# A change to a kernel

A Trainium2 kernel in raw Bass. Each change is traced through the code before it is run; then its result is given, and at the end why.

## The inputs

From the reference program:

~~~python
kernel_name = 'mk_perceiver_d2_seqx_r4_a836a7'
~~~

The reference program's inputs, by name, type and shape:

~~~text
x: float32 [4, 256, 256]
ctx_1024: float32 [4, 4096, 256]
mask_1x1xSxS2_fk1: float32 [1, 1, 256, 4096]
L0_xattn_wq: float32 [256, 256]
L0_xattn_bq: float32 [256]
L0_xattn_wk: float32 [256, 256]
L0_xattn_bk: float32 [256]
L0_xattn_wv: float32 [256, 256]
L0_xattn_bv: float32 [256]
L0_xattn_wo: float32 [256, 256]
L0_xattn_bo: float32 [256]
L0_attn_Wqk: float32 [256, 256]
L0_attn_Wv: float32 [256, 256]
L0_attn_Wo: float32 [256, 256]
L0_attn_tau: float32 [16, 1, 1]
L0_ffn_Wg: float32 [256, 8]
L0_ffn_W_in: float32 [8, 256, 1024]
L0_ffn_W_out: float32 [8, 512, 256]
L1_xattn_Wq: float32 [256, 512]
L1_xattn_Wk: float32 [256, 512]
L1_xattn_Wv: float32 [256, 512]
L1_xattn_Wo: float32 [512, 256]
L1_xattn_bo: float32 [256]
L1_attn_norm_w: float32 [256]
L1_attn_Wq: float32 [256, 256]
L1_attn_Wk: float32 [256, 128]
L1_attn_Wv: float32 [256, 128]
L1_attn_Wo: float32 [256, 256]
L1_attn_gate: float32 []
L1_attn_log_temperature: float32 []
L1_ffn_w1: float32 [1024, 256]
L1_ffn_b1: float32 [1024]
L1_ffn_w2: float32 [256, 1024]
L1_ffn_b2: float32 [256]
~~~

## The kernel

This version passes the check below. Parts that the changes do not touch are left out, as marked.

~~~python
from contextlib import ExitStack, contextmanager
import concourse.bass as bass
from concourse import mybir
F32 = mybir.dt.float32
BF16 = mybir.dt.bfloat16
U32 = mybir.dt.uint32
ALU = mybir.AluOpType
ACT = mybir.ActivationFunctionType
AX = mybir.AxisListType
P = 128
D = 256
KT = D // P
B = 4
S = 256
QT = S // P
N = B * S
NT = N // P
S2 = 4096
CH = 512
TPC = CH // P
PAIRS = S2 // CH // 2
UNITS = 16
NEG = -1.0e30
LOWEST = -3.0e38
MAGIC = 12582912.0
class Ctx:
    def __init__(self, nc):
        self.nc = nc
        self.stack = None
        self.held = []
    def sem(self, name):
        self.held.append(self.stack.enter_context(self.nc.semaphore(name)))
        return self.held[-1]
    @contextmanager
    def stage(self):
        with ExitStack() as self.stack:
            yield
            with self.nc.Block() as block:
                @block.gpsimd
                def _(pool):
                    for held in self.held:
                        pool.sem_clear(held)
            self.held = []
def constants(c, ident, identb, ones, x_in, x_rows, tag):
    nc = c.nc
    cleared, made, copied = c.sem(tag + "cleared"), c.sem(tag + "made"), c.sem(tag + "copied")
    with nc.Block() as block:
        @block.gpsimd
        def _(pool):
            pool.memset(ident[:], 0.0).then_inc(cleared, 1)
            pool.memset(ones[:], 1.0).then_inc(cleared, 1)
            pool.wait_ge(cleared, 2)
            pool.affine_select(out=ident[:], in_=ident[:], compare_op=ALU.not_equal, fill=1.0, base=0,
                               pattern=[[-1, P]], channel_multiplier=1).then_inc(made, 1)
            pool.wait_ge(made, 1)
            pool.tensor_copy(identb[:], ident[:]).then_inc(made, 1)
        @block.sync
        def _(sp):
            sp.dma_start(x_rows.ap(), x_in.rearrange("b s d -> (b s) d")).then_inc(copied, 16)
            sp.wait_ge(copied, 16)
def layer_norm(c, x_rows, xn, xnT, ident, tag):
# ... lines 62 to 64 left out
    with ExitStack() as s:
        x = s.enter_context(nc.sbuf_tensor(tag + "x", [P, NT, D], F32))
        st = s.enter_context(nc.sbuf_tensor(tag + "st", [P, NT, 6], F32))
        mv = s.enter_context(nc.sbuf_tensor(tag + "mv", [P, NT, 2], F32))
        var = s.enter_context(nc.sbuf_tensor(tag + "var", [P, NT], F32))
        std = s.enter_context(nc.sbuf_tensor(tag + "std", [P, NT], F32))
        r = s.enter_context(nc.sbuf_tensor(tag + "r", [P, 5, NT], F32))
        ps = [s.enter_context(nc.psum_tensor(f"{tag}ps{i}", [P, 512], F32)) for i in range(8)]
        block = s.enter_context(nc.Block())
        @block.sync
        def _(sp):
            sp.dma_start(x[:], x_rows.ap().rearrange("(t p) d -> p t d", p=P)).then_inc(x_loaded, 16)
        @block.vector
        def _(dve):
# ... lines 79 to 101 left out
        def _(pe):
            for t in range(NT):
                pe.wait_ge(normed, t + 1)
                for k in range(KT):
                    mm = pe.transpose(ps[t][:, k * P:(k + 1) * P], xn[:, t, k * P:(k + 1) * P], ident[:])
                mm.then_inc(turned, 1)
        @block.scalar
        def _(act):
            act.wait_ge(stats, 2 * NT + 1)
            act.activation(std[:], var[:], ACT.Sqrt).then_inc(root, 1)
            for t in range(NT):
                act.wait_ge(turned, t + 1)
                act.activation(xnT[:, :, t * P:(t + 1) * P],
                               ps[t][:, 0:D].rearrange("p (k n) -> p k n", k=KT), ACT.Copy).then_inc(kept, 1)
            act.wait_ge(kept, NT)
def split_queries(c, xnT, w_q, b_q, scale, HD, qs, tag):
    nc = c.nc
    G = HD // P
    w_loaded, q_ready, q_cut, q_left, q_stored = (c.sem(tag + n) for n in
                                                  ("w_loaded", "q_ready", "q_cut", "q_left", "q_stored"))
    with ExitStack() as s:
        w = s.enter_context(nc.sbuf_tensor(tag + "w", [P, KT, HD], F32))
        bias = s.enter_context(nc.sbuf_tensor(tag + "bias", [P, G], F32))
        q = s.enter_context(nc.sbuf_tensor(tag + "q", [P, G, N], F32))
        rest = s.enter_context(nc.sbuf_tensor(tag + "rest", [P, G, N], F32))
        parts = s.enter_context(nc.sbuf_tensor(tag + "parts", [P, 3, G, N], BF16))
        ps = [s.enter_context(nc.psum_tensor(f"{tag}ps{i}", [P, 512], F32)) for i in range(8)]
# ... lines 129 to 132 left out
        def _(sp):
            sp.dma_start(w[:], w_q.rearrange("(k p) n -> p k n", p=P)).then_inc(w_loaded, 16)
            if b_q is not None:
                sp.dma_start(bias[:], b_q.rearrange("(g p) -> p g", p=P),
                             allow_slow_non_contiguous=True).then_inc(w_loaded, 16)
            for i, part_of in enumerate((1, 3, 4)):
                sp.wait_ge(q_cut, part_of * G)
                sp.dma_start(qs.ap()[i].rearrange("(g p) n -> p g n", p=P), parts[:, i]).then_inc(q_stored, 16)
            sp.wait_ge(q_stored, 48)
        @block.tensor
        def _(pe):
            pe.wait_ge(w_loaded, loads)
            for g in range(G):
                for half in range(halves):
                    for k in range(KT):
                        mm = pe.matmul(ps[(g * halves + half) % 8][:], w[:, k, g * P:(g + 1) * P],
                                       xnT[:, k, half * 512:(half + 1) * 512], start=k == 0, stop=k == KT - 1)
                    mm.then_inc(q_ready, 1)
        @block.scalar
        def _(act):
            act.wait_ge(w_loaded, loads)
            for g in range(G):
                for half in range(halves):
                    act.wait_ge(q_ready, g * halves + half + 1)
                    act.activation(q[:, g, half * 512:(half + 1) * 512], ps[(g * halves + half) % 8][:],
                                   ACT.Identity, bias=bias[:, g:g + 1] if b_q is not None else 0.0).then_inc(q_left, 1)
# ... lines 159 to 174 left out
def scale_mask(c, mask, bias_qk, bias_kq, ident, tag):
    nc = c.nc
    loaded, scaled, turned, kept, stored = (c.sem(tag + n) for n in ("loaded", "scaled", "turned", "kept", "stored"))
    KEYS = S2 // P
    with ExitStack() as s:
        m = s.enter_context(nc.sbuf_tensor(tag + "m", [P, QT, S2], F32))
        mT = s.enter_context(nc.sbuf_tensor(tag + "mT", [P, KEYS, S], F32))
        ps = [s.enter_context(nc.psum_tensor(f"{tag}ps{i}", [P, 512], F32)) for i in range(8)]
        block = s.enter_context(nc.Block())
        @block.sync
        def _(sp):
            for i in range(QT):
                sp.dma_start(m[:, i], mask[0, 0].rearrange("(i p) k -> p i k", p=P)[:, i]).then_inc(loaded, 16)
            sp.wait_ge(scaled, QT)
            sp.dma_start(bias_qk.ap().rearrange("(i p) k -> p i k", p=P), m[:]).then_inc(stored, 16)
            sp.wait_ge(kept, KEYS // 2)
            sp.dma_start(bias_kq.ap().rearrange("(t p) q -> p t q", p=P), mT[:]).then_inc(stored, 16)
            sp.wait_ge(stored, 32)
        @block.vector
        def _(dve):
            dve.wait_ge(loaded, 16 * QT)
            for i in range(QT):
                dve.tensor_scalar(m[:, i], m[:, i], -1.0e9, None, ALU.mult).then_inc(scaled, 1)
        @block.tensor
        def _(pe):
            pe.wait_ge(scaled, QT)
            for t in range(KEYS):
                if t % 2 == 0 and t >= 16:
                    pe.wait_ge(kept, t // 2 - 7)
                for i in range(QT):
                    at = (t % 2) * S + i * P
                    mm = pe.transpose(ps[t // 2 % 8][:, at:at + P], m[:, i, t * P:(t + 1) * P], ident[:])
                mm.then_inc(turned, 1)
        @block.scalar
        def _(act):
            for t in range(0, KEYS, 2):
                act.wait_ge(turned, t + 2)
                act.activation(mT[:, t:t + 2, :], ps[t // 2 % 8][:].rearrange("p (t q) -> p t q", t=2),
                               ACT.Copy).then_inc(kept, 1)
def cross_attention(c, H, ctx, w_k, b_k, w_v, qs, k_rows, v_rows, o_rows, sum_rows, bias_qk, bias_kq, short,
# ... lines 215 to 217 left out
    small = H == 16
    dh = 16 if small else 64
    HD = H * dh
    G = HD // P
    VW = dh + 1 if small else dh
    HV = H * VW
    VU = G
    TPV = TPC // VU
    UM = H * QT
    SETS = H * TPC // 4
    HS = 4 if small else 2
    TS = 4 // HS
    SLOT_K, SLOT_Q = (0, 0, 1, 1, 0, 2), (0, 1, 0, 1, 2, 0)
    KQ = 6 * dh if small else P
    NPARTS = 3 if small else 2
    ND = 6 if small else 4
    NDQ = 6 if small else 8
    NDO = 1 if small else 2
    ONE, M0, S0 = 16, 2 * UM, 2 * SETS
    def sem(n):
        return c.sem(tag + n)
    w_loaded, ones_set, ones_put = sem("w_loaded"), sem("ones_set"), sem("ones_put")
    ctx_in, q_in, max_in, o_out, k_out = sem("ctx_in"), sem("q_in"), sem("max_in"), sem("o_out"), sem("k_out")
    bias_in, keys_in, v_out, v_in, biasT_in = ([sem(f"{n}{u}") for u in range(2)] for n in
                                               ("bias_in", "keys_in", "v_out", "v_in", "biasT_in"))
    ctx_turned, ctxT_kept = sem("ctx_turned"), sem("ctxT_kept")
    k_made, k_kept, k_half, k_rest, k_cut2, k_cut3 = (sem(n) for n in
                                                      ("k_made", "k_kept", "k_half", "k_rest", "k_cut2", "k_cut3"))
    v_made, v_kept = sem("v_made"), sem("v_kept")
    scored, reduced, folded, best_reset = sem("scored"), sem("reduced"), sem("folded"), sem("best_reset")
    negated, max_turned, max_cut = sem("negated"), sem("max_turned"), sem("max_cut")
    out_reset, set_scored, biased, probs, used = (sem(n) for n in ("out_reset", "set_scored", "biased", "probs", "used"))
    summed, sums_made, o_kept = sem("summed"), sem("sums_made"), sem("o_kept")
    LOADS = 32 if b_k is None else 48
    def choose(eng, run):
        if short is None:
            run(0)
        else:
            last_only = eng.value_load(short[0:1, 0:1], min_val=0, max_val=1)
            with eng.If(last_only == 1):
                run(PAIRS - 1)
            with eng.Else():
                run(0)
    settled = {n: sem("settled_" + n) for n in ("sp", "dve", "pe")}
    def settle(eng, n):
        eng.sem_inc(settled[n], 1)
    with ExitStack() as s:
        def sb(n, shape, dt=F32):
            return s.enter_context(nc.sbuf_tensor(tag + n, shape, dt))
        keys = sb("keys", [P, PAIRS, 2 * UNITS, CH], BF16)
        query = sb("query", [P, H if small else 3 * H, S], BF16)
        ctx_sb = sb("ctx_sb", [P, TPC, D])
# ... lines 270 to 272 left out
        v_stage = [sb(f"v_stage{u}", [P, TPV, H, VW]) for u in range(2)]
# ... lines 274 to 288 left out
        bank = [s.enter_context(nc.psum_tensor(f"{tag}bank{i}", [P, 512], F32)) for i in range(4)]
        duo = [s.enter_context(nc.psum_tensor(f"{tag}duo{i}", [P, 1024], F32)) for i in range(2)]
# ... lines 291 to 293 left out
        def _(sp):
# ... lines 295 to 309 left out
            def run(lo):
                PAIRS_RUN = PAIRS - lo
                CHUNKS = 2 * PAIRS_RUN
                with sp.Fori(0, B) as b:
                    sp.wait_ge(o_kept, b + ONE)
                    mine = bass.ds(b * S, S)
                    if small:
                        for i, part in enumerate(SLOT_Q):
                            sp.dma_start(query[i * dh:(i + 1) * dh, :, :],
                                         qs.ap()[part, :, mine].rearrange("(h d) q -> d h q", d=dh)).then_inc(q_in, 16)
                    else:
                        for part in range(2):
                            for row in (0, dh):
                                sp.dma_start(query[row:row + dh, part * H:(part + 1) * H, :],
                                             qs.ap()[part, :, mine].rearrange("(h d) q -> d h q", d=dh)).then_inc(q_in, 16)
                        for odd in range(2):
                            for top, part in ((0, 0 if odd else 2), (dh, 2 if odd else 0)):
                                sp.dma_start(query[top:top + dh, 2 * H + odd:3 * H:2, :],
                                             qs.ap()[part, :, mine].rearrange("(h o d) q -> o d h q", d=dh, o=2)[odd]
                                             ).then_inc(q_in, 16)
                    def load_ctx(p, u):
                        sp.wait_ge(ctx_turned, b * CHUNKS + (p - lo) * 2 + (u + ONE))
                        sp.dma_start(ctx_sb[:], ctx[bass.ds(b, 1), bass.ds(p * 2 * CH + u * CH, CH), :]
                                     .rearrange("b (t k) c -> k (b t) c", k=P)).then_inc(ctx_in, 16)
                    def load_bias(p, u):
                        if masked:
                            sp.wait_ge(reduced, (b * CHUNKS + (p - lo) * 2) * UM + (u * UM - UM + M0))
                            settle(sp, "sp")
                            sp.dma_start(bias[u][:], bias_qk.ap()[:, bass.ds(p * 2 * CH + u * CH, CH)]
                                         .rearrange("(i q) k -> q i k", q=P)).then_inc(bias_in[u], 16)
                    def store_chunk(p, u):
                        n = b * CHUNKS + (p - lo) * 2
                        sp.wait_ge(k_cut2, n * G + (u + 1) * G)
                        sp.wait_ge(k_cut3, n * G + (u + 1) * G)
                        if small:
                            sp.dma_start(k_rows.ap()[u].rearrange("i (g k) n -> k i g n", k=P), kparts[:]).then_inc(k_out, 16)
                            sp.wait_ge(k_out, n * 16 + (u * 16 + 16))
                            for i, part in enumerate(SLOT_K):
                                sp.dma_start(keys[i * dh:(i + 1) * dh, bass.ds(p, 1), u * UNITS:(u + 1) * UNITS, :]
                                             .rearrange("d p h n -> d (p h) n"),
                                             k_rows.ap()[u, part].rearrange("(h d) n -> d h n", d=dh)).then_inc(keys_in[u], 16)
                        else:
                            for part in range(2):
                                for odd in range(2):
                                    to, at = dh * (1 - odd), u * UNITS + 2 * odd + part
                                    sp.dma_start(keys[to:to + dh, bass.ds(p, 1), at:(u + 1) * UNITS:4, :]
                                                 .rearrange("d p h n -> d (p h) n"),
                                                 kparts[dh * odd:dh * odd + dh, part]).then_inc(keys_in[u], 16)
                        for v in range(VU):
                            sp.wait_ge(v_kept, n * VU + (u * VU + v + 1 + ONE))
                            rows = bass.ds(b * S2 + p * 2 * CH + (u * CH + v * TPV * P), TPV * P)
                            sp.dma_start(v_rows.ap()[rows, :].rearrange("(t k) c -> k t c", k=P),
                                         v_stage[v % 2][:].rearrange("p t h w -> p t (h w)")).then_inc(v_out[v % 2], 16)
                    def pair(p, last):
                        load_ctx(p, 1)
                        store_chunk(p, 0)
                        load_bias(p, 1)
                        if not last:
                            load_ctx(p + 1, 0)
                        store_chunk(p, 1)
                        if not last:
                            load_bias(p + 1, 0)
# ... lines 372 to 381 left out
                    for i in range(2):
                        sp.wait_ge(v_out[i], b * (CHUNKS * VU * 8) + (CHUNKS * VU * 8 + ONE))
                    settle(sp, "sp")
                    with sp.Fori(lo, PAIRS) as p:
                        n = b * CHUNKS + (p - lo) * 2
                        for u in range(2):
                            sp.wait_ge(used, n * SETS + (u * SETS - SETS + S0))
                            rows = bass.ds(b * S2 + p * 2 * CH + u * CH, CH)
                            sp.dma_start(value[u][:], v_rows.ap()[rows, :].rearrange("(t k) c -> k t c", k=P)).then_inc(v_in[u], 16)
                            if masked:
                                sp.dma_start(biasT[u][:], bias_kq.ap()[bass.ds(p * 2 * CH + u * CH, CH), :]
                                             .rearrange("(t k) q -> k t q", k=P)).then_inc(biasT_in[u], 16)
                    sp.wait_ge(o_kept, b + 1 + ONE)
                    sp.dma_start(o_rows.ap()[bass.ds(b, 1)].rearrange("b p n -> (b p) n"), slot[0]).then_inc(o_out, 16)
                    if not small:
                        sp.dma_start(sum_rows.ap()[bass.ds(b, 1)].rearrange("b p n -> (b p) n"), slot[1]).then_inc(o_out, 16)
            choose(sp, run)
            sp.wait_ge(o_out, B * NDO * 16)
        @block.gpsimd
        def _(pool):
            if small:
                pool.memset(work[96:128, 0:2048].bitcast(BF16), 1.0).then_inc(ones_set, 1)
                for u in range(2):
                    pool.wait_ge(ones_set, u + 1)
                    pool.memset(v_stage[u][:], 1.0).then_inc(ones_set, 1)
            else:
                pool.memset(onesb[:], 1.0).then_inc(ones_set, 1)
# ... lines 409 to 411 left out
            def run(lo):
                PAIRS_RUN = PAIRS - lo
                CHUNKS = 2 * PAIRS_RUN
                with pool.Fori(0, B) as b:
                    with pool.Fori(lo, PAIRS) as p:
                        for u in range(2):
                            m = (b * CHUNKS + (p - lo) * 2) * G + u * G
                            def third_part(g):
                                pool.wait_ge(k_cut2, m + (g + 1))
                                if not small:
                                    pool.wait_ge(k_rest, m + (g + 2 + ONE if g < G - 1 else G + ONE))
                                pool.tensor_tensor(kparts[:, NPARTS - 1, g], rest[g % 2], kparts[:, NPARTS - 2, g],
                                                   ALU.subtract).then_inc(k_cut3, 1)
                            for g in range(G):
# ... lines 426 to 428 left out
                                else:
# ... lines 430 to 436 left out
                                    pool.tensor_tensor(rest[g % 2][odd], kf[g % 2][odd],
                                                       keys[odd, bass.ds(p, 1), u * UNITS + 4 * g + 2, :].rearrange("d p n -> d (p n)"),
                                                       ALU.subtract).then_inc(k_rest, 1)
                                if g >= 1:
# ... lines 441 to 446 left out
        def _(act):
            act.sem_inc(v_kept, ONE)
            act.sem_inc(o_kept, ONE)
            if not masked:
# ... lines 451 to 455 left out
            def run(lo):
                PAIRS_RUN = PAIRS - lo
                CHUNKS = 2 * PAIRS_RUN
                with act.Fori(0, B) as b:
                    with act.Fori(lo, PAIRS) as p:
                        for u in range(2):
                            n = b * CHUNKS + (p - lo) * 2
                            def second_part(g):
                                act.wait_ge(k_rest, n * G + (u * G + g + 1 + ONE))
                                act.activation(kparts[:, NPARTS - 2, g], rest[g % 2], ACT.Copy).then_inc(k_cut2, 1)
                            act.wait_ge(ctx_turned, n + (u + 1 + ONE))
                            for k in range(KT):
                                ins = act.activation(ctxT[:, k, :], bank[k][:], ACT.Copy)
                            ins.then_inc(ctxT_kept, 1)
                            if u == 1:
                                act.wait_ge(keys_in[0], (b * PAIRS_RUN + (p - lo)) * (ND * 16) + ND * 16)
                            else:
                                act.wait_ge(keys_in[1], (b * PAIRS_RUN + (p - lo)) * (ND * 16) + ONE)
                            for g in range(G):
                                act.wait_ge(k_made, n * G + (u * G + g + 1))
                                act.wait_ge(k_rest, n * G + (u * G + g - 1 + ONE))
                                shifted = bk[:, g:g + 1] if b_k is not None else 0.0
                                act.activation(kf[g % 2], bank[2 + g % 2][:], ACT.Identity, bias=shifted)
                                if small:
                                    act.activation(kparts[:, 0, g], bank[2 + g % 2][:], ACT.Identity,
                                                   bias=shifted).then_inc(k_kept, 1)
                                else:
                                    for odd in range(2):
                                        rows = slice(odd * dh, odd * dh + dh)
                                        for slab in range(2):
                                            at = u * UNITS + 4 * g + 2 * odd + slab
                                            ins = act.activation(keys[rows, bass.ds(p, 1), at, :].rearrange("d p n -> d (p n)"),
                                                                 bank[2 + g % 2][rows, :], ACT.Copy)
                                    ins.then_inc(k_kept, 1)
                                if g >= 1:
                                    second_part(g - 1)
                            second_part(G - 1)
                            for v in range(VU):
                                act.wait_ge(v_made, n * VU + (u * VU + v + 1))
                                act.wait_ge(v_out[v % 2], n * (VU * 8) + ((u * VU // 2 + v // 2) * 16 + ONE))
                                act.activation(v_stage[v % 2][:, :, :, 0:dh],
                                               bank[v % 2][:].rearrange("p (t h w) -> p t h w", t=TPV, h=H),
                                               ACT.Copy).then_inc(v_kept, 1)
                    with act.Fori(lo, PAIRS) as p:
                        for i in range(2 * SETS):
                            m = (b * CHUNKS + (p - lo) * 2) * SETS
                            if masked:
                                act.wait_ge(biased, m + (i + 1 + S0))
                                act.activation(slot[i % 4], slot[i % 4], ACT.Exp).then_inc(probs, 1)
                            else:
                                act.wait_ge(set_scored, m + (i + 1))
                                act.wait_ge(used, m + (i - 3 + S0))
                                act.wait_ge(summed, m * TS + ((i - 3) * TS + S0))
# ... lines 509 to 521 left out
        def _(dve):
# ... lines 523 to 527 left out
            def run(lo):
                PAIRS_RUN = PAIRS - lo
                CHUNKS = 2 * PAIRS_RUN
                with dve.Fori(0, B) as b:
# ... lines 532 to 559 left out
                    dve.tensor_tensor(neg_parts[:, 2, :], neg_rest[:], neg_parts[:, 1, :], ALU.subtract).then_inc(max_cut, 1)
                    dve.wait_ge(v_kept, b * (CHUNKS * VU) + (CHUNKS * VU + ONE))
                    dve.memset(bank[0][:], 0.0)
                    ins = dve.memset(bank[1][:], 0.0)
# ... lines 564 to 591 left out
        def _(pe):
# ... lines 593 to 598 left out
            def run(lo):
                PAIRS_RUN = PAIRS - lo
                CHUNKS = 2 * PAIRS_RUN
                with pe.Fori(0, B) as b:
                    def counted(p):
                        return b * CHUNKS + (p - lo) * 2
                    def turn(p, u):
                        n = counted(p)
                        pe.wait_ge(ctx_in, n * 16 + (u * 16 + 16))
                        pe.wait_ge(v_kept, n * VU + (u * VU + ONE))
                        for k in range(KT):
                            for t in range(TPC):
                                mm = pe.transpose(bank[k][:, t * P:(t + 1) * P], ctx_sb[:, t, k * P:(k + 1) * P], ident[:])
                        mm.then_inc(ctx_turned, 1)
                    def make_keys(p, u, g):
                        n = counted(p)
                        pe.wait_ge(ctxT_kept, n + (u + 1))
                        if g >= 2:
                            pe.wait_ge(k_kept, n * G + (u * G + g - 1))
                        for k in range(KT):
                            mm = pe.matmul(bank[2 + g % 2][:], wk[:, k, g * P:(g + 1) * P], ctxT[:, k, :],
                                           start=k == 0, stop=k == KT - 1)
                        mm.then_inc(k_made, 1)
                    def make_values(p, u, v):
                        n = counted(p)
                        if v >= 2:
                            pe.wait_ge(v_kept, n * VU + (u * VU + v - 1 + ONE))
                        for t in range(TPV):
                            for k in range(KT):
                                at = (v * TPV + t) * P
                                mm = pe.matmul(bank[v % 2][:, t * HD:(t + 1) * HD], ctxT[:, k, at:at + P], wv[:, k, :],
                                               start=k == 0, stop=k == KT - 1)
                        mm.then_inc(v_made, 1)
                    def score(p, u, i):
# ... lines 633 to 638 left out
                        if small:
                            mm = pe.matmul(quad[i % 4], query[0:KQ, h, q],
                                           keys[0:KQ, bass.ds(p, 1), u * UNITS + h, :].rearrange("k p n -> k (p n)"),
                                           start=True, stop=True)
                        else:
                            for x, (tile, slab) in enumerate(((0, 0), (1, 0), (2, 1))):
                                mm = pe.matmul(quad[i % 4], query[:, tile * H + h, q],
                                               keys[:, bass.ds(p, 1), u * UNITS + 2 * h + slab, :].rearrange("k p n -> k (p n)"),
                                               start=x == 0, stop=x == 2)
                        mm.then_inc(scored, 1)
                    STEPS = "tkkvv" if small else "tkkvkvkvv"
                    GAP = 2 if small else 1
                    def make(p, u, x):
                        if x < len(STEPS):
                            g = STEPS[:x].count(STEPS[x])
                            if STEPS[x] == "t":
                                turn(p, u)
                            elif STEPS[x] == "k":
                                make_keys(p, u, g)
                            else:
                                make_values(p, u, g)
                    def score_chunk(p, u, after):
                        for i in range(UM):
                            score(p, u, i)
                            if after is not None and i % GAP == 0:
                                make(*after, i // GAP)
                    for x in range(len(STEPS)):
                        make(lo, 0, x)
                    pe.wait_ge(q_in, b * (NDQ * 16) + NDQ * 16)
# ... lines 668 to 725 left out
def project_heads(c, H, o_rows, sum_rows, b_v, w_o, b_o, x_rows, ones, tag):
    nc = c.nc
    small = H == 16
# ... lines 729 to 732 left out
    W = 4 * S
    with ExitStack() as s:
        def sb(n, shape, dt=F32):
            return s.enter_context(nc.sbuf_tensor(tag + n, shape, dt))
# ... lines 737 to 747 left out
        ps = [s.enter_context(nc.psum_tensor(f"{tag}ps{i}", [P, 512], F32)) for i in range(8)]
        block = s.enter_context(nc.Block())
        NW = 9 if small else 2
        @block.sync
        def _(sp):
            sp.dma_start(o[:], o_rows.ap().rearrange("b p n -> p b n")).then_inc(o_in, 16)
            if not small:
                sp.dma_start(sums[:], sum_rows.ap().rearrange("b p n -> p b n")).then_inc(o_in, 16)
            sp.dma_start(bo[:], b_o.rearrange("(a n) -> a n", a=1)).then_inc(w_in, 16)
            if small:
# ... lines 758 to 764 left out
            else:
                sp.dma_start(wo[:], w_o.rearrange("(g p) n -> p g n", p=P)).then_inc(w_in, 16)
            sp.dma_start(x[:], x_rows.ap().rearrange("(t p) d -> p t d", p=P)).then_inc(x_in, 16)
            sp.wait_ge(added, NT)
            sp.dma_start(x_rows.ap().rearrange("(t p) d -> p t d", p=P), x[:]).then_inc(stored, 16)
            sp.wait_ge(stored, 16)
        @block.gpsimd
        def _(pool):
            if small:
                pool.memset(wo[:], 0.0).then_inc(cleared, 1)
                pool.memset(bv[:], 0.0).then_inc(cleared, 1)
                pool.memset(pick[:], 0.0).then_inc(cleared, 1)
                pool.wait_ge(cleared, 3)
                view = pick[:].rearrange("k (j d) -> k j d", j=4)
                pool.affine_select(out=view, in_=view, compare_op=ALU.not_equal, fill=1.0, base=-16,
                                   pattern=[[-32, 4], [0, 32]], channel_multiplier=1).then_inc(chosen, 1)
# ... lines 781 to 824 left out
def channel_attention(c, xnT, w_qk, w_v, w_o, tau, x_rows, ident, ones, tag):
    nc = c.nc
    DH = 16
    w_in, picks, tau_col = c.sem(tag + "w_in"), c.sem(tag + "picks"), c.sem(tag + "tau_col")
    qk_made, qk_kept, v_made, v_kept = (c.sem(tag + n) for n in ("qk_made", "qk_kept", "v_made", "v_kept"))
    gram_made, step, norms, exped, mixed, mix_kept = (c.sem(tag + n) for n in
                                                     ("gram_made", "step", "norms", "exped", "mixed", "mix_kept"))
    x_in, projected, added, stored = (c.sem(tag + n) for n in ("x_in", "projected", "added", "stored"))
    GB = B * KT
    with ExitStack() as s:
        def sb(n, shape, dt=F32):
            return s.enter_context(nc.sbuf_tensor(tag + n, shape, dt))
# ... lines 837 to 850 left out
        ps = [s.enter_context(nc.psum_tensor(f"{tag}ps{i}", [P, 512], F32)) for i in range(8)]
        block = s.enter_context(nc.Block())
        @block.sync
        def _(sp):
            for w, src in ((wqk, w_qk), (wv, w_v), (wo, w_o)):
                sp.dma_start(w[:], src.rearrange("(k p) n -> p k n", p=P)).then_inc(w_in, 16)
            sp.dma_start(tau_sb[:], tau.rearrange("h a b -> h (a b)")).then_inc(w_in, 16)
            sp.dma_start(x[:], x_rows.ap().rearrange("(t p) d -> p t d", p=P)).then_inc(x_in, 16)
            sp.wait_ge(added, NT)
            sp.dma_start(x_rows.ap().rearrange("(t p) d -> p t d", p=P), x[:]).then_inc(stored, 16)
            sp.wait_ge(stored, 16)
        @block.gpsimd
        def _(pool):
            pool.memset(pick[:], 1.0).then_inc(picks, 1)
            pool.wait_ge(picks, 1)
            pool.affine_select(out=pick[:], in_=pick[:], compare_op=ALU.is_ge, fill=0.0, base=0,
                               pattern=[[1, D]], channel_multiplier=-DH).then_inc(picks, 1)
            pool.wait_ge(picks, 2)
            pool.affine_select(out=pick[:], in_=pick[:], compare_op=ALU.is_ge, fill=0.0, base=DH - 1,
                               pattern=[[-1, D]], channel_multiplier=DH).then_inc(picks, 1)
        @block.tensor
        def _(pe):
# ... lines 873 to 884 left out
            for i in range(KT * 2):
                if i >= 2:
                    pe.wait_ge(v_kept, i - 1)
                for k in range(KT):
                    mm = pe.matmul(ps[4 + i % 2][:], wv[:, k, i // 2 * P:(i // 2 + 1) * P],
# ... lines 890 to 902 left out
            mm.then_inc(norms, 1)
            pe.wait_ge(v_kept, 2 * KT)
            for i in range(GB):
                if i >= 4:
# ... lines 907 to 918 left out
        def _(act):
# ... lines 920 to 922 left out
            for i in range(KT * 2):
                act.wait_ge(v_made, i + 1)
                act.activation(vT[:, i // 2, i % 2 * 512:i % 2 * 512 + 512], ps[4 + i % 2][:], ACT.Copy).then_inc(v_kept, 1)
            act.wait_ge(step, 11)
            for i in range(GB):
# ... lines 928 to 979 left out
def route(c, xnT, w_g, gate, ones, onesb, tag):
    nc = c.nc
    E = 8
    CAP = 320
    w_in, built, logits, step, exped, counted = (c.sem(tag + n) for n in
                                                 ("w_in", "built", "logits", "step", "exped", "counted"))
    with ExitStack() as s:
        def sb(n, shape, dt=F32):
            return s.enter_context(nc.sbuf_tensor(tag + n, shape, dt))
# ... lines 989 to 1000 left out
        ps = [s.enter_context(nc.psum_tensor(f"{tag}ps{i}", [P, 512], F32)) for i in range(2)]
        block = s.enter_context(nc.Block())
        @block.sync
        def _(sp):
            sp.dma_start(wg[:], w_g.rearrange("(k p) n -> p k n", p=P)).then_inc(w_in, 16)
        @block.gpsimd
        def _(pool):
            pool.memset(upto[:], 1.0).then_inc(built, 1)
            pool.memset(onesb[:], 1.0).then_inc(built, 1)
            for e in range(E):
                pool.memset(iota[:, e:e + 1], float(e)).then_inc(built, 1)
            pool.wait_ge(built, 2 + E)
            pool.affine_select(out=upto[:], in_=upto[:], compare_op=ALU.is_ge, fill=0.0, base=0,
                               pattern=[[1, P]], channel_multiplier=-1).then_inc(built, 1)
# ... lines 1015 to 1030 left out
        def _(act):
            act.wait_ge(step, 3)
            act.activation(pr[:], lg[:], ACT.Exp).then_inc(exped, 1)
        @block.vector
        def _(dve):
            def wide(a, n=NT):
                return a.unsqueeze(2).broadcast_to([P, n, E])
# ... lines 1038 to 1092 left out
def experts(c, xnT, gate, w_in_all, w_out_all, x_rows, tag):
    nc = c.nc
    E, F = 8, 512
    FT = F // P
    HALVES = N // 512
    ONE = 16
# ... lines 1099 to 1101 left out
    with ExitStack() as s:
        def sb(n, shape, dt=F32):
            return s.enter_context(nc.sbuf_tensor(tag + n, shape, dt))
# ... lines 1105 to 1109 left out
        ps = [s.enter_context(nc.psum_tensor(f"{tag}ps{i}", [P, 512], F32)) for i in range(8)]
        block = s.enter_context(nc.Block())
        TH = 512 // P
        OUTS = HALVES * TH
        HIDS = HALVES * FT
        @block.sync
        def _(sp):
            sp.dma_start(x[:], x_rows.ap().rearrange("(t p) d -> p t d", p=P)).then_inc(x_in, 16)
            with sp.Fori(0, E // 2) as e:
                for u in range(2):
                    sp.wait_ge(out_made, e * (2 * OUTS) + (u * OUTS - OUTS + 2 * OUTS))
                    sp.dma_start(win[u][:], w_in_all[bass.ds(e * 2 + u, 1)].rearrange("e (k p) n -> p (e k) n", p=P)).then_inc(win_in[u], 16)
                    sp.dma_start(wout[u][:], w_out_all[bass.ds(e * 2 + u, 1)].rearrange("e (k p) n -> p (e k) n", p=P)).then_inc(wout_in[u], 16)
            sp.wait_ge(added, E * OUTS + ONE)
            sp.dma_start(x_rows.ap().rearrange("(t p) d -> p t d", p=P), x[:]).then_inc(stored, 16)
            sp.wait_ge(stored, 16)
        @block.tensor
# ... lines 1127 to 1153 left out
        def _(act):
            with act.Fori(0, E // 2) as e:
                for i in range(2 * HIDS):
                    act.wait_ge(hidden, e * (2 * HIDS) + (i + 1))
                    act.wait_ge(gated, e * (2 * HIDS) + (i - 1 + ONE))
                    act.activation(ga[i % 2][:], ps[2 * (i % 2)][:], ACT.Gelu).then_inc(gelued, 1)
# ... lines 1160 to 1181 left out
def refine_root(dve, step, at, var, root, tmp):
    dve.reciprocal(tmp[:, 0], root).then_inc(step, 1)
    dve.wait_ge(step, at + 1)
    dve.tensor_tensor(tmp[:, 1], tmp[:, 0], tmp[:, 0], ALU.mult).then_inc(step, 1)
    dve.wait_ge(step, at + 2)
    dve.tensor_tensor(tmp[:, 2], tmp[:, 1], var, ALU.mult).then_inc(step, 1)
    dve.wait_ge(step, at + 3)
    dve.tensor_scalar(tmp[:, 1], tmp[:, 2], -0.5, 1.5, ALU.mult, ALU.add).then_inc(step, 1)
    dve.wait_ge(step, at + 4)
    dve.tensor_tensor(tmp[:, 3], tmp[:, 1], tmp[:, 0], ALU.mult).then_inc(step, 1)
def self_attention(c, xn, xnT, norm_w, w_q, w_k, w_v, w_o, gate, log_t, x_rows, ident, ones, tag):
    nc = c.nc
    H, KV, DH = 4, 2, 64
    NQK = (H + KV) * DH
    w_in, x_in, step, rooted, spread, scaled = (c.sem(tag + n) for n in
                                               ("w_in", "x_in", "step", "rooted", "spread", "scaled"))
# ... lines 1198 to 1202 left out
    with ExitStack() as s:
        def sb(n, shape, dt=F32):
            return s.enter_context(nc.sbuf_tensor(tag + n, shape, dt))
# ... lines 1206 to 1222 left out
        duo = [s.enter_context(nc.psum_tensor(f"{tag}duo{i}", [P, 1024], F32)) for i in range(3)]
        mixp = s.enter_context(nc.psum_tensor(tag + "mixp", [P, 512], F32))
        outp = s.enter_context(nc.psum_tensor(tag + "outp", [P, 512], F32))
        block = s.enter_context(nc.Block())
        @block.sync
        def _(sp):
# ... lines 1229 to 1238 left out
            sp.dma_start(two[:, 1:2], log_t).then_inc(w_in, 16)
            sp.dma_start(x[:], x_rows.ap().rearrange("(t p) d -> p t d", p=P)).then_inc(x_in, 16)
            sp.wait_ge(added, NT)
            sp.dma_start(x_rows.ap().rearrange("(t p) d -> p t d", p=P), x[:]).then_inc(stored, 16)
            sp.wait_ge(stored, 16)
        @block.gpsimd
        def _(pool):
            pool.memset(cmask[:], 0.0).then_inc(masks, 1)
            pool.wait_ge(masks, 1)
            for i in range(QT):
                pool.affine_select(out=cmask[:, i, :], in_=cmask[:, i, :], compare_op=ALU.is_ge, fill=NEG, base=i * P,
                                   pattern=[[-1, S]], channel_multiplier=1).then_inc(masks, 1)
# ... lines 1251 to 1412 left out
def feed_forward(c, xn, w1, b1, w2, b2, x_rows, out, identb, ones, tag):
    nc = c.nc
    F = 1024
    FT = F // P
    w_in, x_in, wstep, summed, step, rooted = (c.sem(tag + n) for n in ("w_in", "x_in", "wstep", "summed", "step", "rooted"))
# ... lines 1418 to 1422 left out
    with ExitStack() as s:
        def sb(n, shape, dt=F32):
            return s.enter_context(nc.sbuf_tensor(tag + n, shape, dt))
# ... lines 1426 to 1441 left out
        tp = [s.enter_context(nc.psum_tensor(f"{tag}tp{i}", [P, 1024], BF16)) for i in range(2)]
        up = [s.enter_context(nc.psum_tensor(f"{tag}up{i}", [P, 1024], F32)) for i in range(2)]
        down = [s.enter_context(nc.psum_tensor(f"{tag}down{i}", [P, 512], F32)) for i in range(2)]
        block = s.enter_context(nc.Block())
        @block.sync
        def _(sp):
            sp.dma_start(w1_sb[:], w1.rearrange("(k p) n -> p k n", p=P)).then_inc(w_in, 16)
            sp.dma_start(w2_sb[:], w2.rearrange("(k p) n -> p k n", p=P)).then_inc(w_in, 16)
            sp.dma_start(brow[:, 0:F], b1.rearrange("(a n) -> a n", a=1)).then_inc(w_in, 16)
            sp.dma_start(brow[:, F:], b2.rearrange("(a n) -> a n", a=1)).then_inc(w_in, 16)
            sp.dma_start(x[:], x_rows.ap().rearrange("(t p) d -> p t d", p=P)).then_inc(x_in, 16)
            rows = out.rearrange("b s d -> (b s) d").rearrange("(t p) d -> p t d", p=P)
            for t in range(0, NT, 2):
                sp.wait_ge(added, t + 2)
                sp.dma_start(rows[:, t:t + 2, :], y[:, t:t + 2, :]).then_inc(stored, 16)
            sp.wait_ge(stored, 8 * NT)
        @block.tensor
# ... lines 1459 to 1612 left out
            def add_out(t):
                dve.wait_ge(down_made, t + 1)
                dve.scalar_tensor_tensor(y[:, t, :], down[t % 2][:, 0:D], back2[:, t:t + 1], x[:, t, :],
                                         ALU.mult, ALU.add).then_inc(added, 1)
# ... lines 1617 to 1626 left out
def perceiver(nc, a, out, stages=range(1, 7)):
    with ExitStack() as stack:
        c = Ctx(nc)
        x_rows = nc.dram_tensor("x_rows", [N, D], F32, kind="Internal")
        o_rows = nc.dram_tensor("o_rows", [B, P, 1024], F32, kind="Internal")
        sum_rows = nc.dram_tensor("sum_rows", [B, P, 1024], F32, kind="Internal")
        q0 = nc.dram_tensor("q0", [3, 256, N], BF16, kind="Internal")
        q1 = nc.dram_tensor("q1", [3, 512, N], BF16, kind="Internal")
        k0 = nc.dram_tensor("k0", [2, 3, 256, CH], BF16, kind="Internal")
        v0 = nc.dram_tensor("v0", [B * S2, 16 * 17], F32, kind="Internal")
        v1 = nc.dram_tensor("v1", [B * S2, 8 * 64], F32, kind="Internal")
        bias_qk = nc.dram_tensor("bias_qk", [S, S2], F32, kind="Internal")
        bias_kq = nc.dram_tensor("bias_kq", [S2, S], F32, kind="Internal")
        ident = stack.enter_context(nc.sbuf_tensor("ident", [P, P], F32))
        identb = stack.enter_context(nc.sbuf_tensor("identb", [P, P], BF16))
        ones = stack.enter_context(nc.sbuf_tensor("ones", [P, P], F32))
        with c.stage():
            constants(c, ident, identb, ones, a["x"], x_rows, "c_")
        def normed(s, tag):
            xn = s.enter_context(nc.sbuf_tensor(tag + "xn", [P, NT, D], F32))
            xnT = s.enter_context(nc.sbuf_tensor(tag + "xnT", [P, KT, N], F32))
            layer_norm(c, x_rows, xn, xnT, ident, tag)
            return xn, xnT
# ... lines 1650 to 1664 left out
        if 3 in stages:
            with c.stage(), ExitStack() as s:
                _, xnT = normed(s, "n2_")
                gate = s.enter_context(nc.sbuf_tensor("gate", [P, NT, 8], F32))
                onesb = s.enter_context(nc.sbuf_tensor("onesb", [P, P], BF16))
# ... lines 1670 to 1689 left out
_INS = ["x", "ctx_1024", "mask_1x1xSxS2_fk1", "L0_xattn_wq", "L0_xattn_bq", "L0_xattn_wk", "L0_xattn_bk",
# ... lines 1691 to 1694 left out
def kernel(**inputs):
# ... lines 1696 to 1700 left out
    for name in _INS:
# ... lines 1702 to 1705 left out
        args[name] = nc.dram_tensor(name + "_in", v.shape, mybir.dt.from_np(v.dtype), kind="ExternalInput").ap()
    out = nc.dram_tensor("out", (B, S, D), F32, kind="ExternalOutput").ap()
# ... lines 1708 to 1711 left out
~~~

## The check

Each version is built for the chip and then run in the instruction-level simulator with its race detector on. The run must end, and the outputs must be finite and agree with the reference within bounds. A version can fail by a data race, a semaphore race, a deadlock, NaN or inf, wrong values, a read of memory that it has not written, or a refusal by the build. The simulator fills memory that was never written with NaN and refuses most reads of bytes that still belong to an earlier tile.

## Change 1, to the kernel above

~~~diff
--- before.py
+++ after.py
@@ -229,6 +229,7 @@
     TS = 4 // HS
     SLOT_K, SLOT_Q = (0, 0, 1, 1, 0, 2), (0, 1, 0, 1, 2, 0)
     KQ = 6 * dh if small else P
+    STEPS = "tkkvv" if small else "tkkvkvkvv"
     NPARTS = 3 if small else 2
     ND = 6 if small else 4
     NDQ = 6 if small else 8
@@ -339,6 +340,13 @@
                                          .rearrange("(i q) k -> q i k", q=P)).then_inc(bias_in[u], 16)
                     def store_chunk(p, u):
                         n = b * CHUNKS + (p - lo) * 2
+                        def store_values(v):
+                            sp.wait_ge(v_kept, n * VU + (u * VU + v + 1 + ONE))
+                            rows = bass.ds(b * S2 + p * 2 * CH + (u * CH + v * TPV * P), TPV * P)
+                            sp.dma_start(v_rows.ap()[rows, :].rearrange("(t k) c -> k t c", k=P),
+                                         v_stage[v % 2][:].rearrange("p t h w -> p t (h w)")).then_inc(v_out[v % 2], 16)
+                        for v in range(VU - 2):
+                            store_values(v)
                         sp.wait_ge(k_cut2, n * G + (u + 1) * G)
                         sp.wait_ge(k_cut3, n * G + (u + 1) * G)
                         if small:
@@ -355,11 +363,8 @@
                                     sp.dma_start(keys[to:to + dh, bass.ds(p, 1), at:(u + 1) * UNITS:4, :]
                                                  .rearrange("d p h n -> d (p h) n"),
                                                  kparts[dh * odd:dh * odd + dh, part]).then_inc(keys_in[u], 16)
-                        for v in range(VU):
-                            sp.wait_ge(v_kept, n * VU + (u * VU + v + 1 + ONE))
-                            rows = bass.ds(b * S2 + p * 2 * CH + (u * CH + v * TPV * P), TPV * P)
-                            sp.dma_start(v_rows.ap()[rows, :].rearrange("(t k) c -> k t c", k=P),
-                                         v_stage[v % 2][:].rearrange("p t h w -> p t (h w)")).then_inc(v_out[v % 2], 16)
+                        for v in range(VU - 2, VU):
+                            store_values(v)
                     def pair(p, last):
                         load_ctx(p, 1)
                         store_chunk(p, 0)
@@ -471,7 +476,7 @@
                                 act.wait_ge(keys_in[0], (b * PAIRS_RUN + (p - lo)) * (ND * 16) + ND * 16)
                             else:
                                 act.wait_ge(keys_in[1], (b * PAIRS_RUN + (p - lo)) * (ND * 16) + ONE)
-                            for g in range(G):
+                            def keep_keys(g):
                                 act.wait_ge(k_made, n * G + (u * G + g + 1))
                                 act.wait_ge(k_rest, n * G + (u * G + g - 1 + ONE))
                                 shifted = bk[:, g:g + 1] if b_k is not None else 0.0
@@ -489,13 +494,19 @@
                                     ins.then_inc(k_kept, 1)
                                 if g >= 1:
                                     second_part(g - 1)
-                            second_part(G - 1)
-                            for v in range(VU):
+                            def keep_values(v):
                                 act.wait_ge(v_made, n * VU + (u * VU + v + 1))
                                 act.wait_ge(v_out[v % 2], n * (VU * 8) + ((u * VU // 2 + v // 2) * 16 + ONE))
                                 act.activation(v_stage[v % 2][:, :, :, 0:dh],
                                                bank[v % 2][:].rearrange("p (t h w) -> p t h w", t=TPV, h=H),
                                                ACT.Copy).then_inc(v_kept, 1)
+                            for x, step in enumerate(STEPS):
+                                if step == "k":
+                                    keep_keys(STEPS[:x].count("k"))
+                                elif step == "v":
+                                    keep_values(STEPS[:x].count("v"))
+                                    if x == STEPS.rindex("k") + 1:
+                                        second_part(G - 1)
                     with act.Fori(lo, PAIRS) as p:
                         for i in range(2 * SETS):
                             m = (b * CHUNKS + (p - lo) * 2) * SETS
@@ -646,7 +657,6 @@
                                                keys[:, bass.ds(p, 1), u * UNITS + 2 * h + slab, :].rearrange("k p n -> k (p n)"),
                                                start=x == 0, stop=x == 2)
                         mm.then_inc(scored, 1)
-                    STEPS = "tkkvv" if small else "tkkvkvkvv"
                     GAP = 2 if small else 1
                     def make(p, u, x):
                         if x < len(STEPS):
~~~

### Trace

**Step 1. Hunks, in order.**
- Hunk 1 defines `STEPS` at the top of `cross_attention`, beside `KQ`. It touches no memory.
- Hunk 2 is on the SP queue, in `store_chunk`. It adds `store_values(v)` and issues v = 0..VU-3 before the waits on `k_cut2` and `k_cut3`. It touches `v_stage`, `v_rows`, `v_kept` and `v_out`.
- Hunk 3 makes the old value loop run only over v = VU-2, VU-1, after the keys stores.
- Hunk 4 is on ACT: the loop over g becomes `keep_keys(g)`, with the body kept. It touches banks 2 and 3, `kf`, `kparts`, `keys`, `k_kept` and `k_cut2`.
- Hunk 5 makes the ACT value loop `keep_values(v)`, called in `STEPS` order, with `second_part(G - 1)` after the first v that follows the last k. It touches banks 0 and 1, `v_stage` and `v_kept`.
- Hunk 6 drops the PE-local `STEPS`.

**Step 2. Names and trip counts.** `STEPS` is assigned before the engine functions and is still read by `make`; the string is the same. The closures read `n`, `u`, `p` and `b` and are called at once. In `keep_keys`, `ins`, `rows` and `at` are assigned and used inside it.

Small: HD=256, G=VU=2, TPV=2. ACT order: k0, k1 with second 0, v0, second 1, v1. `rindex("k")` is 2, so x=3 triggers it.

Large: HD=512, G=VU=4, TPV=1. The k positions are 1, 2, 4, 6 and the v positions are 3, 5, 7, 8. ACT order: k0, k1+s0, v0, k2+s1, v1, k3+s2, v2, s3, v3. `second_part(G - 1)` is issued exactly once in both cases, and every increment count per chunk is unchanged.

**Step 3. Does SP still release ACT in the large case?** Chunk n=0, u=0. ACT v0 waits `v_out[0]` >= 0+ONE, and v1 the same on `v_out[1]`. ACT v2 waits `(0 + 1) * 16 + ONE`, which is the completed store of v0. ACT now stands there before s3, and SP needs s3 through `sp.wait_ge(k_cut2, n * G + (u + 1) * G)`. With the old SP order this would be a cycle.

The new order has `for v in range(VU - 2): store_values(v)` first: v=0 needs `v_kept` >= 1+ONE and v=1 needs 2+ONE, both incremented by ACT before v2. The stores go out, v2 runs, s3 raises `k_cut2` to 4, SP sends keys, then stores v2 and v3. ACT v3 waits only for v1's store, already issued. The cycle is cut by that loop.

**Step 4. Middle trip, n=2, u=1 (large).** SP order in `pair` is `load_ctx(p, 1)`, `store_chunk(p, 0)`, `load_bias(p, 1)`, `load_ctx(p + 1, 0)`, `store_chunk(p, 1)`. ACT v0 waits `v_out[0]` >= 2*32 + 2*16 + ONE, the v2 store of chunk (p,0), at the tail of `store_chunk(p, 0)`; that tail waits only for `v_kept` of its own chunk. ACT v2 waits for 3*16 on top of 2*32, this chunk's v0 store. Before it, SP waits for `ctx_turned` of (p,1).

Turn (p,1) is made by PE after score 0 of (p,0), ahead of any v. `load_bias(p + 1, 0)` comes after `store_chunk(p, 1)` and serves the next even chunk only. No printed edge returns to ACT's work behind these waits. In the last pair `load_ctx(p + 1, 0)` is absent, which only removes a wait.

**Step 5. Does PE produce in ACT's order?** PE runs t, k0, k1, v0, k2, v1, k3, v2, v3 from the same string. k2 needs `k_kept` >= 1, k3 needs 2, v2 needs `v_kept` 1+ONE, v3 needs 2+ONE. ACT raises each of these before it waits for the matching product. With GAP=1 the nine steps fit inside UM=16 scores.

The added delay is that s3 now follows v2, made after score 7. Pool's `third_part(3)` follows s3. The DVE reductions are left out; the printed edges show `k_rest` feeding s3, and v2 not needing s3.

**Step 6. PSUM banks.** Can PE overwrite a bank still being read? In `make_keys`, the next chunk's k0 and k1 on banks 2 and 3 have no `k_kept` wait. PE passes `pe.wait_ge(v_kept, n * VU + (u * VU + ONE))` in `turn` first, so the previous v3 is complete. ACT issues v3 after k3, and the Trainium skill's PSUM page states the ScalarE queue is strict FIFO. Issue order alone is not completion, however; the direct closing edge is that v2 waits on SP's chain only for values. For k3, s3 precedes v3 and waits `k_rest` of g=3, which needs the split of the kept k3. So k3's reads are finished before v3 is even issued. Banks 0 and 1: v2 waits v0's `v_kept`; the next turn waits for all four.

**Step 7. `v_stage` and `v_out`.** v2 overwrites `v_stage[0]` only after v0's full 16. Store v2 is issued after `v_kept` for v2, hence after v0's store landed, so two transfers never share `v_out[0]` in flight. This meets the DMA page's rule of one semaphore per slot in flight. `v_rows` ranges for v=0..3 are disjoint 128-row blocks, read only after the `v_out` waits following the pairs.

**Step 8. Small case and its ones column.** VU-2 is 0, so SP order is unchanged. v0 moves ahead of s1. Could it write `v_stage[0]` ahead of Pool's memset of 1.0? `keep_keys(1)` calls s0 first, waiting `k_rest` >= 1+ONE. Its producer in the small branch is left out. If it is Pool, it follows the memsets, and the memset of `v_stage[1]` is preceded by a wait covering `v_stage[0]`. v1 still follows s1 as before. v0's own wait, `v_out[0]` >= n*16 + u*16 + ONE, is the previous chunk's store, independent of s1.

**Step 9. `kparts`, `rest`, `kf`.** The sequence k0, k1, s0, k2, s1, k3, s2, s3 on ACT is unchanged, with the same `k_rest` waits. The keys DMAs still wait for full `k_cut2` and `k_cut3`; the next chunk's first write of `kparts` still follows the `keys_in` wait. DVE's `wait_ge(v_kept, ...)` before clearing banks needs the last v, which still follows `second_part(G - 1)`.

**Step 10. Weighing.** No printed line yields a fault. The riskiest new point is ACT's v2 wait placed before s3; it is closed by SP's early `store_values(0)` and `store_values(1)`. The riskiest access is v0 into `v_stage[0]` in the small case, ordered through s0's `k_rest` wait as far as the printed lines show. Residual doubt lies in the omitted DVE order and that producer. The forecast is that this version should pass.

Verdict before the run: it passes the check (chance of passing: 85 in 100).

### Result

The version passed the check.

## Why change 1 passed

A near version deadlocked:

~~~text
DeadlockException: Deadlock detected!
simulate(): machine quiescent with 7 timeline(s) still parked — deadlock:
  Core 0: SP waits for ACT, ACT waits for SP.
  The program has branches, so an instruction said to be still to come may never run.
  Core 0: SP is stuck at I-6172 (EventSemaphore, just before kernel.py:356): a1_k_cut2 (Sem100) is 3 and must be >= 4. ACT I-6833 (Activation, kernel.py:466) adds 1 on each pass of its loop, and ACT is stuck in that loop at I-6922; 7 more instructions would add to it.
[cut]
~~~

From that version to this one:

~~~diff
--- before.py
+++ after.py
@@ -341,4 +341,11 @@
                     def store_chunk(p, u):
                         n = b * CHUNKS + (p - lo) * 2
+                        def store_values(v):
+                            sp.wait_ge(v_kept, n * VU + (u * VU + v + 1 + ONE))
+                            rows = bass.ds(b * S2 + p * 2 * CH + (u * CH + v * TPV * P), TPV * P)
+                            sp.dma_start(v_rows.ap()[rows, :].rearrange("(t k) c -> k t c", k=P),
+                                         v_stage[v % 2][:].rearrange("p t h w -> p t (h w)")).then_inc(v_out[v % 2], 16)
+                        for v in range(VU - 2):
+                            store_values(v)
                         sp.wait_ge(k_cut2, n * G + (u + 1) * G)
                         sp.wait_ge(k_cut3, n * G + (u + 1) * G)
@@ -357,9 +364,6 @@
                                                  .rearrange("d p h n -> d (p h) n"),
                                                  kparts[dh * odd:dh * odd + dh, part]).then_inc(keys_in[u], 16)
-                        for v in range(VU):
-                            sp.wait_ge(v_kept, n * VU + (u * VU + v + 1 + ONE))
-                            rows = bass.ds(b * S2 + p * 2 * CH + (u * CH + v * TPV * P), TPV * P)
-                            sp.dma_start(v_rows.ap()[rows, :].rearrange("(t k) c -> k t c", k=P),
-                                         v_stage[v % 2][:].rearrange("p t h w -> p t (h w)")).then_inc(v_out[v % 2], 16)
+                        for v in range(VU - 2, VU):
+                            store_values(v)
                     def pair(p, last):
                         load_ctx(p, 1)
~~~

The weak place is the a1_ call with eight heads, where VU = G = 4. ACT now runs v2 before `second_part(3)`. In the first chunk v2 waits for `v_out[0]` >= 16 + ONE, which is SP's store of v0. `second_part(3)` would bring `k_cut2` to 4.

In the near version SP stood at `sp.wait_ge(k_cut2, n * G + (u + 1) * G)` before issuing any value store. The message gives exactly that state: `a1_k_cut2` is 3 and must be >= 4, with ACT stuck at I-6922. The printed part does not name ACT's wait, but it says that ACT waits for SP, and of ACT's printed waits between `second_part(2)` and the add of `second_part(3)` only v2's on `v_out[0]` is met by SP's stores.

In the version that passes, `for v in range(VU - 2): store_values(v)` stands ahead of that wait. The stores of v0 and v1 need only `v_kept` 1 + ONE and 2 + ONE, which ACT raises before v2. v2 then runs and `second_part(3)` follows. v2 and v3 stay in the later loop.

With sixteen heads VU - 2 is 0 and SP's order is the old one; there v0 and v1 wait only for stores of the previous chunk. The original kernel was safe with the late stores because ACT finished every `second_part` before its first value. The deciding rule comes from the code: a blocking wait must not precede, on its own queue, the store that lets the other queue meet it.

On a chip. No chip run of this version is shown, and a pass in the simulator leaves that open.

The trace in hindsight. The forecast was right. Step 3 decided it: it found the cycle through `k_cut2` and `v_out[0]` and the early loop that cuts it, and the near run's count of 3 against 4 agrees. Step 6 has a false statement: "the direct closing edge is that v2 waits on SP's chain only for values". ACT's v2 orders no read of banks 2 and 3; `turn`'s wait on `v_kept` does, and for k3 `second_part(3)`'s wait on `k_rest` too, which the same step also gives. The other numbers recount correctly. Steps 5, 6, 8 and 9 lean on left-out DVE or Pool lines, steps 4 and 5 on the left-out PE calls of `score_chunk`, step 8 openly on a guess at the `k_rest` producer; the pass settles these doubts for the simulator.

To carry over. When one queue's work is interleaved in a new order, walk the peer queue's blocking waits in issue order. Check that each buffer-freeing store the new order needs comes before any wait on work now placed after it.
